# A change to a kernel

A Trainium2 kernel in raw Bass. Each change is traced through the code before it is run; then its result is given, and at the end why.

## The inputs

The reference program's inputs, by name, type and shape:

~~~text
x: float32 [6250, 256]
src: int32 [100000]
dst: int32 [100000]
edge_weight: float32 [100000]
L0_mix_W_qk: float32 [2, 256, 256]
L0_mix_b_qk: float32 [2, 256]
L0_mix_W_v: float32 [256, 256]
L0_mix_b_v: float32 [256]
L0_mix_gamma: float32 [256]
L0_mix_beta: float32 [256]
L0_ffn_gamma: float32 [256]
L0_ffn_beta: float32 [256]
L0_ffn_Wr: float32 [256, 8]
L0_ffn_br: float32 [8]
L0_ffn_W1: float32 [8, 256, 512]
L0_ffn_b1: float32 [8, 512]
L0_ffn_W2: float32 [8, 512, 256]
L0_ffn_b2: float32 [8, 256]
~~~

## The kernel

This version passes the check below. Parts that the changes do not touch are left out, as marked.

~~~python
from contextlib import ExitStack
import concourse.bass as bass
from concourse import mybir
F32 = mybir.dt.float32
BF16 = mybir.dt.bfloat16
I32 = mybir.dt.int32
U32 = mybir.dt.uint32
ALU = mybir.AluOpType
ACT = mybir.ActivationFunctionType
AX_X = mybir.AxisListType.X
P = 128
PI = 3.141592653589793
# ... lines 13 to 16 left out
def gnn_layer(nc, x, src, dst, edge_weight, W_qk, b_qk, W_v, b_v, bn_gamma, bn_beta,
              gamma, beta, Wr, br, W1, b1, W2, b2, out):
    N, D = x.shape
    NE = src.shape[0]
    NX, _, H = W1.shape
    KB = D // P
# ... lines 23 to 34 left out
    G = 3
# ... lines 36 to 54 left out
    LEVELS = 6
    NEWT = 2 * LEVELS
# ... lines 57 to 65 left out
    DC = D + 2 * NX + 2
    AVG = D + 2 * NX
# ... lines 68 to 73 left out
    with ctx:
# ... lines 75 to 134 left out
        chunk = Carve(R1)
        turned_rows = chunk(KB, G * P)
        assert chunk.at <= early_rows.at
        chunk.at = early_rows.at
# ... lines 139 to 146 left out
        last16 = chunk(G, dt=BF16)
# ... lines 148 to 155 left out
        Wc = chunk(G, P)
        Jt = chunk(G, P)
        chunk.at += (4 - G) * 14 * P
        at_both = chunk.at
        Both = chunk(G, D)
        chunk.at = at_both + 4 * D
        Bmat = chunk(G, D)
        Rt = chunk(G, D, dt=BF16)
        STm = chunk(G, D)
        GT = chunk(G, KB * P)
# ... lines 166 to 172 stand in the diff
        events_r = found_at(RC, BK * REC)
        events_h = found_at(HC, BK * HREC)
# ... lines 175 to 178 left out
        found_at.at = at_pick
        past_h, mask_h, picked_h = found_at(HC, BK + 1), found_at(HC, BK), found_at(HC, HREC, BK)
        assert found_at.at <= at_both
        found_at.at = at_pick
# ... lines 183 to 185 left out
        found_at.at = at_both
# ... lines 187 to 189 left out
        w_lo, w_hi, t_of, t_at, not_t, rank, is_pair, second, valid, ahead_by, span, same, both_in, factor_of, cos_of, sin_of, sign_of, less_of = [found_at(NCH) for _ in range(18)]
# ... lines 191 to 193 left out
        wk, wv, Pacc, wq, wqT, bn = [soft(KB, D) for _ in range(6)]
        bvB = soft(D)
        addrow = Pacc.rearrange("p k d -> p (k d)")[:, 0:DC]
        addhi = Pacc.rearrange("p k d -> p (k d)")[:, DC:DC + DC // 2].bitcast(BF16)
        turned0 = soft(KB, D)
# ... lines 199 to 210 left out
        before = tabled(CK * P)
# ... lines 212 to 241 left out
        ident = sb("ident", [P, P])
# ... lines 243 to 245 left out
        ones = sb("ones", [P, P])
# ... lines 247 to 273 left out
        flush = sb("flush", [P, 2, KB])
        calm = sb("calm", [P, 2, KB])
        seen = sb("seen", [P, 2, G])
        found = sb("found", [P, G])
        Mrot = sb("Mrot", [P, KB, D])
        comb = sb("comb", [P, KB, DC])
        small = sb("small", [P, 16])
        unread = sb("unread", [P, 8])
        bq_c = sb("bq_c", [P, KB])
# ... lines 283 to 286 left out
        bet_c = sb("bet_c", [P, KB])
        wr_s = sb("wr_s", [P, KB, NX])
        wrg = sb("wrg", [P, KB, NX])
        add_c = sb("add_c", [P, KB])
        stdv = sb("stdv", [P, NT])
        brB = sb("brB", [P, NX])
        b1c = sb("b1c", [P, NX, H // P])
        addparts = sb("addparts", [96, DC], BF16)
# ... lines 295 to 303 left out
        n_groups_i = sb("n_groups_i", [1, 1], I32)
# ... lines 305 to 346 left out
        bank = [twin_banks[i // 2][:, 512 * (i % 2):512 * (i % 2) + 512] for i in range(8)]
# ... lines 348 to 351 left out
        TB, apV, misc = bank[4], bank[5], bank[7]
        apM = [bank[6][:, 0:D], bank[5][:, D:2 * D]]
        S = {}
        for n in ("const consts tables edges keys_loaded bias_k wload xld0a xld0b xld1 xld2 xld3 xld4 xld5 xld_tail sines dve act pool pe ends_in "
                  "xn_ready xT_psum xT_done keys_psum ebias_ready exp_done exT_psum exT_done "
                  "mix_psum mix_acc LT_psum o1_psum W_done o2_psum Y_done Jt_own Lleft_own V_psum V_done M_psum M_done "
                  "blk_seen rows_in pos_seen recs_in found_own flds_own flds_ready taken Ot_ready scaled_rows TB_psum marks_ready Lready B_ready GT_psum GT_done Rt_ready ST_ready Y_ready D_psum D_done "
                  "incl_out ends_out angles_done rstd_ready ngroups combT_ok comb_pe comb_dve setup_own wrg_ok x2_psum x2_done "
                  "std_need squared std_done scl_ready z_ready msk_ready rank_psum slot_ready "
# ... lines 361 to 367 stand in the diff
            return nc.Fori(lo, hi, engines=bass.OrderedEngineSet([eng.engine]), head_slot={eng.engine: 0})
        def chain(eng, s):
# ... lines 370 to 379 left out
        def settle(eng):
            eng.sem_inc(S["dve_settled"] if eng is nc.vector else S["pool_settled"], 1)
        def parts_of(v):
            return v[0:EVEN], v[EVEN:EP]
        def bcast_row(ap, n):
            return ap.rearrange("(a n) -> a n", a=1).broadcast_to([P, n])
# ... lines 386 to 391 left out
        HIST, BASES, PAIR_SUMS, TURNED, ROW, BACK, TURNED_BACK, OVERS, U_A, U_B, SWAPPED = range(1, 12)
        ROWS_OF, FULL_ROWS, HISTORY, SCALES, FLUSHED = range(1, 6)
# ... lines 394 to 400 stand in the diff
            return HK if g < HG else RK
        def cells_of(g):
# ... lines 403 to 410 left out
        def cells_view(span):
            g0, g1, _ = span
# ... lines 413 to 450 left out
        def _(sp):
# ... lines 452 to 464 left out
            for dstt, s in ((hi_raw.bitcast(I32), src), (hj_raw.bitcast(I32), dst), (h_theta, edge_weight)):
                sp.dma_start(dstt, s[0:HP * HL].rearrange("(p l) -> p l", p=HP)).then_inc(S["edges_h"], 16)
# ... lines 467 to 473 left out
            sp.dma_start(wr_s[:, :, :], Wr.rearrange("(k p) e -> p k e", p=P)).then_inc(S["wload"], 16)
# ... lines 475 to 482 left out
            sp.dma_start(erec_d[NE:NE + 2 * P, :].rearrange("(p l) r -> p (l r)", l=2), padrec[:, :]).then_inc(S["erec_out"], 16)
            sp.dma_start(hrec_d[HP * HL:HP * HL + BK, :].rearrange("(o l) r -> o (l r)", o=1), zrow[0:1, 0:BK * HREC]).then_inc(S["hrec_out"], 16)
            sp.wait_ge(S["sines"], 4)
            for into, out_of in zip(parts_of(erec_d[0:NE, :].rearrange("(p l) r -> p (l r)", p=EP)), parts_of(erec.rearrange("p l r -> p (l r)"))):
                sp.dma_start(into, out_of).then_inc(S["erec_out"], 16)
            sp.wait_ge(S["edge_dve"], HEADED)
            sp.wait_ge(S["edge_pool"], HEADS)
            sp.dma_start(hrec_d[0:HP * HL, :].rearrange("(p l) r -> p (l r)", p=HP), hrec.rearrange("p l r -> p (l r)")).then_inc(S["hrec_out"], 16)
            sp.dma_start(incl_d[NB:NB + 1, :], zrow[0:1, 0:BL]).then_inc(S["incl_out"], 16)
            sp.wait_ge(S["edge_pool"], NUMBERS_OUT)
# ... lines 493 to 497 left out
            sp.dma_start(ends, ends_d.rearrange("a b -> (a b)").rearrange("(o n) -> o n", o=1).broadcast_to([P, NB])).then_inc(S["ends_in"], 16)
# ... lines 499 to 502 left out
            sp.wait_ge(S["erec_out"], 48)
            sp.wait_ge(S["hrec_out"], 32)
# ... lines 505 to 556 left out
        def _(pool):
# ... lines 558 to 635 left out
            pool.sem_inc(S["edge_pool"], 1)
# ... lines 637 to 640 left out
            pool.sem_inc(S["edge_pool"], 1)
# ... lines 642 to 644 left out
            pool.sem_inc(S["edge_pool"], 1)
            link(TSp(hrec[:, :, 0], h_incl, sums4[0:HP, 1:2], 1.0, ALU.add, ALU.mult))
            pool.sem_inc(S["edge_pool"], 1)
# ... lines 648 to 658 left out
            def gather_recs(k):
                pool.wait_ge(S["idx_set"], k + 2)
                settle(pool)
                for g in range(G):
                    nc.gpsimd.indirect_dma_start(
                        out=recs[:, g, :], out_offset=None, in_=erec_d,
                        in_offset=bass.IndirectOffsetOnAxis(ap=idx[:, 1, g:g + 1], axis=0)).then_inc(S["recs_in"], 16)
            def gather_pairs():
# ... lines 667 to 671 left out
                TSp(idx[:, 1, :], found[:, :], 0.5, None, ALU.mult).then_inc(S["idx_set"], 1)
                gather_recs(0)
            def gather_steps(k):
                pool.wait_ge(S["flds_own"], k * PERF)
                settle(pool)
                TSp(idx[:, 1, :], rawpos[:, :], float(NE), None, ALU.min).then_inc(S["idx_set"], 1)
                gather_recs(k)
# ... lines 679 to 683 left out
            def gather_head():
                for c in range(HC):
                    nc.gpsimd.indirect_dma_start(
                        out=events_h[:, c, :], out_offset=None, in_=hrec_d.rearrange("(b l) r -> b (l r)", l=BK),
                        in_offset=bass.IndirectOffsetOnAxis(ap=block_of[:, c:c + 1], axis=0)).then_inc(S["ev3"], 16)
            def fields(k):
# ... lines 690 to 695 left out
                pool.wait_ge(S["recs_in"], k * (16 * G) + 16 * G)
# ... lines 697 to 740 left out
            pool.wait_ge(S["erec_out"], 48)
# ... lines 742 to 746 left out
            pool.wait_ge(S["hrec_out"], 32)
# ... lines 748 to 751 left out
            pool.sem_inc(S["edge_pool"], 1)
# ... lines 753 to 758 left out
            pool.sem_inc(S["edge_pool"], 1)
# ... lines 760 to 764 left out
            gather_steps(1)
            fields(1)
# ... lines 767 to 772 left out
            nc.gpsimd.tensor_scalar(ident2, ident[:, :], 2.0, None, ALU.mult)
            nc.gpsimd.memset(STm[:, :, :], 0.0).then_inc(S["empty_group"], 1)
# ... lines 775 to 787 stand in the diff
                part = addparts[32 * i:32 * i + 1, :]
                pl(nc.gpsimd.tensor_copy(addhi, addrow))
                pl(nc.gpsimd.tensor_copy(part, addhi[32 * i:32 * i + 1, :]))
# ... lines 791 to 796 stand in the diff
                    out=send_d, out_offset=bass.IndirectOffsetOnAxis(ap=slot_all[0:r, t, c:c + 1], axis=0),
                    in_=row_all[0:r, t, :], in_offset=None).then_inc(S["next_sent" if c else "top_sent"], 16)
# ... lines 799 to 803 left out
            def send_back(i, b, into):
                pool.wait_ge(S["y_done"], i + 3)
                settle(pool)
# ... lines 807 to 854 left out
        def _(act):
            eps, eps_sq = small[:, 0:1], small[:, 12:13]
            act.wait_ge(S["consts"], 1)
            def deviations(i):
                act.wait_ge(S["xstats_ok"], i + 1)
# ... lines 860 to 882 left out
            def turned_in(q):
                W, at = width(q), tile_at(q) * P
                act.wait_ge(S["xT_psum"], q + 1)
                if tile_at(q) * P + W > LATE_COL and q:
                    act.wait_ge(S["edge_pe"], HIST)
# ... lines 888 to 961 left out
            act.wait_ge(S["edge_pool"], HEAD_ANGLES)
# ... lines 963 to 987 left out
            act.wait_ge(S["edge_pool"], REST_ANGLES)
# ... lines 989 to 994 left out
            def onehot_rows(c, m):
# ... lines 996 to 998 left out
                if c >= RING:
                    act.wait_ge(S["T_psum"], c - RING + 1)
                nc.scalar.activation(onehot[:, c % RING, :], col0[:, :], ACT.Abs, bias=not_t[:, c:c + 1]).then_inc(S["abs_own"], 1)
                act.wait_ge(S["abs_own"], m)
                nc.scalar.activation(onehot[:, c % RING, :], onehot[:, c % RING, :], ACT.Relu, bias=1.0, scale=-1.0).then_inc(S["onehot_ok"], 1)
            def turned_back(into, done):
                act.wait_ge(S["pe"], done)
                nc.scalar.activation(into, TB.rearrange("p (a b) -> p a b", a=KB), ACT.Copy).then_inc(S["act"], 1)
# ... lines 1007 to 1016 left out
            act.wait_ge(S["lamstats_ok"], 1)
            nc.scalar.activation(small[:, 4:6], mvl[:, :, 1], ACT.Sqrt, bias=eps).then_inc(S["act"], 1)
            act.wait_ge(S["lamstats_ok"], 2)
            for kb in range(KB):
                last = nc.scalar.activation(bn[:, kb, :], lam[:, kb, :], ACT.Identity, bias=small[:, 10 + kb:11 + kb], scale=small[:, 8 + kb:9 + kb])
            last.then_inc(S["bn_ok"], 1)
            act.wait_ge(S["ngroups"], 1)
            n = act.value_load(n_groups_i[0:1, 0:1], min_val=1, max_val=4 * NE)
            def apply_v(k, g):
                act.wait_ge(S["V_psum"], k * G + (g + 1))
                nc.scalar.activation(Vs[:, :], apV[:, 0:D], ACT.Copy).then_inc(S["V_done"], 1)
            def moved_GT(k):
                for h, gs in enumerate(HALVES):
                    act.wait_ge(S["GT_psum"], k * 2 + (h + 1))
                    nc.scalar.activation(GT[:, gs[0]:gs[-1] + 1, :], gb[h][:, 0:len(gs), :], ACT.Copy).then_inc(S["GT_done"], 1)
            def better(k, lv):
                into = Yt if lv < LEVELS - 1 else Jt
                d = reach(lv)
                if lv == LEVELS - 1:
                    act.wait_ge(S["Jt_own"], k + 1)
                for hf, gs in enumerate(HALVES):
                    act.wait_ge(S["o2_psum"], k * NEWT + (2 * lv + hf + 1))
                    nc.scalar.activation(into[0:P - d, gs[0]:gs[-1] + 1, d:P], o2[hf][0:P - d, 0:len(gs), d:P], ACT.Copy).then_inc(S["Y_done"], 1)
            def left_of_L(k):
                act.wait_ge(S["Lready"], k + 1)
                nc.scalar.activation(Lleft[:, :, :], LmI[:, :, 0:P // 2], ACT.Copy).then_inc(S["Lleft_own"], 1)
            def inverse_so_far(k):
                act.wait_ge(S["Y_done"], k * NEWT + (2 * LEVELS))
                nc.scalar.activation(Jt[:, :, :], Yt[:, :, :], ACT.Copy).then_inc(S["Jt_own"], 1)
# ... lines 1046 to 1052 stand in the diff
                for g in gs:
                    last = nc.scalar.activation(into[:, g, :], ones_[:, g, :], ACT.Copy, scale=by[:, g:g + 1])
# ... lines 1055 to 1061 stand in the diff
            act.sem_inc(S["Y_done"], 2)
# ... lines 1063 to 1078 stand in the diff
                better(k, 4)
# ... lines 1080 to 1092 stand in the diff
                at = first_tile(q)
                dev = row_all[0:r, at:at + nt, DEV]
                for t in range(at, at + nt):
# ... lines 1096 to 1153 left out
        def _(dve):
# ... lines 1155 to 1158 left out
            own = chain(dve, S["dve_own"])
# ... lines 1160 to 1176 left out
            tail_stats().then_inc(S["xstats_ok"], 1)
            scales(0)
            row_stats("xld0a", 0, 4).then_inc(S["xstats_ok"], 1)
            scales(1)
            row_stats("xld0b", 4, 8).then_inc(S["xstats_ok"], 1)
# ... lines 1182 to 1186 left out
            def maxima(q):
# ... lines 1188 to 1190 left out
                nc.vector.reduce_max(grp_m[:, :], twin_banks[1][:, :].rearrange("p (b n) -> p b n", b=KB)[:, :, 0:W], AX_X).then_inc(S["dve"], 1)
# ... lines 1192 to 1219 left out
                nc.vector.tensor_tensor_scan(incl, in_i, in_j, 0.0, ALU.add, ALU.add).then_inc(S["edge_dve"], 1)
# ... lines 1221 to 1235 left out
                nc.vector.tensor_tensor_scan(h_incl, ones[0:HP, 0:1].broadcast_to([HP, HL]), h_last, 0.0, ALU.mult, ALU.add).then_inc(S["edge_dve"], 1)
            def take_counts():
                dve.wait_ge(S["pe"], 1)
                nc.vector.tensor_copy(sums4[:, :], misc[:, 0:4]).then_inc(S["edge_dve"], 1)
# ... lines 1240 to 1251 left out
                TT(hist_lo[h], by_block(ends_lo, h * half_c, (h + 1) * half_c, P), over_tiles(col16[0:EP, 0:P], half_c), ALU.is_equal).then_inc(S["edge_dve"], 1)
# ... lines 1253 to 1256 left out
                TT(head_hi, by_block(ends_hi16, PB, PB + PH, HC, HP), over_tiles(col16[0:HP, 0:HC], PH), ALU.is_equal).then_inc(S["edge_dve"], 1)
            def take_hist():
                dve.wait_ge(S["edge_pe"], HIST)
                nc.vector.tensor_copy(counted[:, :], misc[:, P:P + NCH]).then_inc(S["edge_dve"], 1)
# ... lines 1261 to 1293 left out
                nc.vector.tensor_tensor_scan(hrec[:, :, 4], h_prod, h_b, 0.0, ALU.mult, ALU.add).then_inc(S["edge_dve"], 1)
            def take_pairs():
                dve.wait_ge(S["edge_pe"], PAIR_SUMS)
                nc.vector.tensor_copy(sums3[:, :], misc[:, 4:7]).then_inc(S["edge_dve"], 1)
# ... lines 1298 to 1314 left out
                    dve.sem_inc(S["edge_dve"], 1)
# ... lines 1316 to 1343 left out
                dve.sem_inc(S["edge_dve"], 1)
# ... lines 1345 to 1361 left out
                nc.vector.tensor_tensor_scan(pair_T, ones[0:NCH, 0:1].broadcast_to([NCH, P]), misc[0:NCH, P:2 * P], 0.0, ALU.mult, ALU.add).then_inc(S["edge_dve"], 1)
# ... lines 1363 to 1371 left out
                dve.sem_inc(S["edge_dve"], 1)
# ... lines 1373 to 1387 left out
            row_stats("xld1", 8, 16).then_inc(S["xstats_ok"], 1)
# ... lines 1389 to 1395 left out
            row_stats("xld3", 24, 32).then_inc(S["xstats_ok"], 1)
# ... lines 1397 to 1406 left out
            row_stats("xld5", 40, 48).then_inc(S["xstats_ok"], 1)
# ... lines 1408 to 1421 left out
            def done(k, i, ins):
                ins.then_inc(S["hits_own"], 1)
                dve.wait_ge(S["hits_own"], k * PER + i)
# ... lines 1425 to 1456 left out
            def find_last(k):
                dve.wait_ge(S["D_psum"], k + 1)
                STT(lastw, misc[:, G * KB:G * KB + G], 0.0, single, ALU.is_equal, ALU.mult).then_inc(S["swap_ready"], 1)
            def first_guess(k):
                dve.wait_ge(S["LT_psum"], k + 1)
                at_least(dve, S["Jt_own"], k)
                at_least(dve, S["o2_psum"], k * NEWT)
                TT(Yt[:, :, :], TB[:, 0:G * P].rearrange("p (g n) -> p g n", g=G),
                   ident2.rearrange("p (a n) -> p a n", a=1).broadcast_to([P, G, P]), ALU.add).then_inc(S["Y_ready"], 1)
            def swap(k):
                dve.wait_ge(S["swap_ready"], k + 1)
                dve.wait_ge(S["ST_ready"], k + 1)
                for dst_, s_ in ((c_t, tgt), (c_o, oth), (c_cs, csb), (c_co, cob), (c_last, lastw), (c_cz, cz)):
                    nc.vector.tensor_copy(dst_, s_)
                nc.vector.tensor_copy(last16, lastw).then_inc(S["swapped"], 1)
                dve.wait_ge(S["swapped"], k + 1)
            def factor(k, lv):
                for hf, gs in enumerate(HALVES):
                    dve.wait_ge(S["o1_psum"], k * NEWT + (2 * lv + hf + 1))
                    w = P - reach(lv)
                    TT(Wc[:, gs[0]:gs[-1] + 1, 0:w], o1[hf][:, 0:len(gs), 0:w], over_tiles(ident2[:, 0:w], len(gs)),
                       ALU.add).then_inc(S["W_done"], 1)
# ... lines 1479 to 1486 left out
            def rows_read(k):
                dve.wait_ge(S["scaled_rows"], k * 4 + 4)
                TT(Both[:, :, D - 1], Both[:, :, D - 1], c_cz, ALU.add).then_inc(S["Bsum_own"], 1)
                dve.wait_ge(S["Bsum_own"], k + 1)
                TT(Bmat[:, :, :], Bmat[:, :, :], Both[:, :, :], ALU.add).then_inc(S["B_ready"], 1)
            def apply_m(k, g):
                for kb in range(KB):
                    dve.wait_ge(S["M_psum"], k * (2 * G) + (2 * g + kb + 1))
# ... lines 1495 to 1501 stand in the diff
            def rank_rows(c):
                g, i = c // CK, c % CK
                n = (i + 1) * P
                at = i * (i + 1) // 2 * P
                dve.wait_ge(S["row_psum"], g + 1)
                STT(matched[:, g % 2, at:at + n], bank[5 + g % 2][:, 0:n], t_of[:, c:c + 1], before[:, CK * P - n:CK * P], ALU.is_equal, ALU.mult,
                    accum_out=rank[:, c:c + 1]).then_inc(S["rank_own"], 1)
            def onehot_rows(c):
                if c >= RING:
                    dve.wait_ge(S["T_psum"], c - RING + 1)
                TS(onehot[:, c % RING, :], col1b, t_of[:, c:c + 1], None, ALU.is_equal).then_inc(S["onehot_dve"], 1)
            def place_events(c):
                K = ranks_of(c // CK)
                dve.wait_ge(S["rank_own"], c + 1)
                if c >= RING_P:
                    dve.wait_ge(S["T_psum"], c - RING_P + 1)
                STT(placed[:, c % RING_P, 2:2 + WIDE * K].rearrange("p (w k) -> p w k", w=WIDE), over_tiles(col0[:, 0:K], WIDE), rank[:, c:c + 1],
                    parts[:, c, :].rearrange("p (w a) -> p w a", a=1).broadcast_to([P, WIDE, K]), ALU.is_equal, ALU.mult).then_inc(S["placed_ok"], 1)
            def build_composites():
                tl = el
                dve.wait_ge(S["T_psum"], NCH)
# ... lines 1523 to 1533 left out
                nc.vector.tensor_reduce(bad[:, 5:6], over.rearrange("p b g -> p (b g)"), AX_X, ALU.add).then_inc(S["pair_dve"], 1)
# ... lines 1535 to 1549 left out
                last.then_inc(S["pair_dve"], 1)
                dve.wait_ge(S["edge_pe"], OVERS)
                tl(nc.vector.tensor_reduce(bad[:, 7:8], bank[6][:, 0:KB], AX_X, ALU.add))
                tl(TT(bad[:, 7:8], bad[:, 7:8], bad[:, 0:1], ALU.add))
# ... lines 1554 to 1559 stand in the diff
                for kb in range(KB):
                    last = nc.vector.bn_stats(lamstats[:, kb, :], lam[:, kb, :])
# ... lines 1562 to 1564 left out
                last.then_inc(S["lamstats_ok"], 1)
# ... lines 1566 to 1578 left out
                dve.wait_ge(S["edge_pe"], U_A)
# ... lines 1580 to 1584 left out
                dve.wait_ge(S["edge_pe"], U_B)
# ... lines 1586 to 1590 left out
                TT(bn_shift, bn_shift, bnb_c[:, :], ALU.add).then_inc(S["lamstats_ok"], 1)
                dve.sem_inc(S["pair_dve"], 1)
                TT(mixab[:, 0, :], cs, ab[:, :, 1], ALU.mult)
                tl(TT(cs, cs, ab[:, :, 0], ALU.mult))
                dve.wait_ge(S["edge_pe"], SWAPPED)
# ... lines 1596 to 1601 left out
                nc.vector.tensor_copy(flush[:, 0, :], hist3[:, :, 0, STEPS])
                tl(nc.vector.tensor_copy(flush[:, 1, :], hist3[:, :, 1, STEPS]))
                tl(nc.vector.copy_predicated(flush[:, :, :].rearrange("p a k -> p (a k)"), slow.broadcast_to([P, 2 * KB]), calm[:, :, :].rearrange("p a k -> p (a k)")))
                dve.sem_inc(S["pair_dve"], 1)
            mix_step(NG12 - 2)
            for kb in range(KB):
                last = nc.vector.tensor_copy(Mrot[:, kb, kb * P:(kb + 1) * P], ident[:, :])
            last.then_inc(S["M_ready"], 1)
            dve.wait_ge(S["wload"], 16 * 10)
# ... lines 1611 to 1616 stand in the diff
            event_rows()
            mix_step(NG12)
# ... lines 1619 to 1639 left out
            for c in range(NCH):
# ... lines 1641 to 1648 left out
                if c == 26:
# ... lines 1650 to 1656 left out
                    last.then_inc(S["pair_dve"], 1)
# ... lines 1658 to 1661 left out
            build_L(0)
            dve.wait_ge(S["M_ready"], 1)
# ... lines 1664 to 1671 stand in the diff
                factor(k, 0)
                swap(k)
# ... lines 1674 to 1732 stand in the diff
            nc.vector.memset(ohb[:, :, :], 0.0)
            nc.vector.memset(topd[:, :], 0.0)
# ... lines 1735 to 1738 left out
            xl = own
# ... lines 1740 to 1743 left out
            def mark(name, ins):
                own.n[0] += 1
                ins.then_inc(S["dve_own"], 1)
                at_own[name] = own.n[0]
            def after_own(name):
                dve.wait_ge(S["dve_own"], at_own[name])
# ... lines 1750 to 1957 left out
        def _(pe):
# ... lines 1959 to 2001 left out
            def histogram():
# ... lines 2003 to 2008 left out
                last.then_inc(S["edge_pe"], 1)
            def bases():
# ... lines 2011 to 2013 left out
                mm(misc[:, 3 * P:3 * P + NCH], ones[:, :], counted[:, :], start=True, stop=True).then_inc(S["edge_pe"], 1)
            def pair_totals():
# ... lines 2016 to 2018 left out
                last.then_inc(S["edge_pe"], 1)
            def turn_factors():
                pe.wait_ge(S["edge_dve"], GAM_IN)
                mm(misc[0:NCH, 0:P], factor_of, ident[:, :], start=True, stop=True)
                mm(misc[0:NCH, P:2 * P], is_pair, ident[:, :], start=True, stop=True).then_inc(S["edge_pe"], 1)
            def chunk_totals():
                pe.wait_ge(S["edge_dve"], SCANNED)
                mm(misc[0:1, 2 * P:2 * P + NCH], gam_T[:, P - 1:P], ident[0:NCH, 0:NCH], start=True, stop=True)
                mm(misc[0:NCH, 2 * P + NCH:2 * P + NCH + 1], tri[0:NCH, 0:NCH], pair_T[:, P - 1:P], start=True, stop=True).then_inc(S["edge_pe"], 1)
            def chunk_starts():
                pe.wait_ge(S["edge_dve"], CARRIED)
                mm(misc[0:NCH, 2 * P + NCH + 1:2 * P + NCH + 2], gam_row[0:1, 0:NCH], ones[0:1, 0:1], start=True, stop=True).then_inc(S["edge_pe"], 1)
            def turn_back():
                pe.wait_ge(S["edge_dve"], RESCALED)
                mm(misc[:, 3 * P:3 * P + NCH], gam_T, ident[0:NCH, 0:NCH], start=True, stop=True)
                mm(misc[:, 3 * P + NCH:3 * P + 2 * NCH], pair_T, ident[0:NCH, 0:NCH], start=True, stop=True).then_inc(S["edge_pe"], 1)
# ... lines 2035 to 2063 left out
            def apply_v(k, g):
                pe.wait_ge(S["M_done"], k * G + (g + 1))
                pe.wait_ge(S["GT_done"], k * 2 + (g // 2 + 1))
                for kb in range(KB):
                    last = mm(apV[:, 0:D], GT[:, g, kb * P:(kb + 1) * P], Mrot[:, kb, :], start=(kb == 0), stop=(kb == KB - 1))
                last.then_inc(S["V_psum"], 1)
            def apply_m(k, g):
# ... lines 2071 to 2077 stand in the diff
                pe.wait_ge(S["Lready"], k + 1)
                for g in range(G):
                    last = tr(TB[:, g * P:(g + 1) * P], LmI[:, g, :], ident[:, :])
# ... lines 2081 to 2085 left out
                last.then_inc(S["D_psum"], 1)
            def count_writes(k):
# ... lines 2088 to 2101 stand in the diff
                    if g == HALVES[g // 2][-1]:
                        last.then_inc(S["GT_psum"], 1)
            def residual(k, lv):
                for hf in range(2):
                    if lv == 0:
                        pe.wait_ge(S["Y_ready"], k + 1)
                    else:
                        pe.wait_ge(S["Y_done"], k * NEWT + (2 * lv + hf + 1))
# ... lines 2110 to 2116 left out
            def better(k, lv):
                for hf in range(2):
                    pe.wait_ge(S["W_done"], k * NEWT + (2 * lv + hf + 1))
                    if lv == 0:
                        pe.wait_ge(S["Y_done"], k * NEWT + (hf + 1))
                    d = reach(lv)
                    for g in HALVES[hf]:
                        last = mm(o2[hf][0:P - d, g % 2, d:P], Wc[:, g, 0:P - d], Yt[:, g, d:P], start=True, stop=True)
                    last.then_inc(S["o2_psum"], 1)
# ... lines 2126 to 2128 left out
            def spread_rows(g):
                if g == 0:
                    pe.wait_ge(S["edge_dve"], GAM_IN)
                if g >= 2:
                    pe.wait_ge(S["rank_own"], CK * (g - 1))
# ... lines 2134 to 2136 left out
                last.then_inc(S["row_psum"], 1)
            def put_events(c):
# ... lines 2139 to 2141 left out
                pe.wait_ge(S["placed_ok"], c + 1)
                pe.wait_ge(S["onehot_dve"] if by_vector(c) else S["onehot_ok"], (c + 1) // 4 if by_vector(c) else c + 1 - c // 4)
# ... lines 2144 to 2146 left out
                last.then_inc(S["T_psum"], 1)
# ... lines 2148 to 2152 left out
            def values():
                pe.wait_ge(S["act"], P_MOVED)
                pe.wait_ge(S["rank_own"], NCH)
                for db in range(KB):
                    for kb in range(KB):
                        last = mm(bank[5][:, db * D:(db + 1) * D], PT[:, kb, db * P:(db + 1) * P], wv[:, kb, :],
                                  start=(kb == 0), stop=(kb == KB - 1))
                last.then_inc(S["pe"], 1)
# ... lines 2161 to 2183 stand in the diff
                for kb in range(KB):
                    last = mm(bank[1][:, rb * D:(rb + 1) * D], bn[:, kb, rb * P:(rb + 1) * P], wqT[:, kb, :],
# ... lines 2186 to 2203 left out
            values()
            pe.wait_ge(S["pair_dve"], FULL_ROWS)
# ... lines 2206 to 2212 stand in the diff
                    for kb in range(KB):
                        last = mm(bank[2 + h][:, (g % 2) * 3 * HS:(g % 2 + 1) * 3 * HS].rearrange("p (w k) -> p w k", w=3),
                                  turned_rows[:, kb, g * P:(g + 1) * P], hist3[:, kb, :, 0:HS], start=(kb == 0), stop=(kb == KB - 1))
                last.then_inc(S["edge_pe"], 1)
# ... lines 2217 to 2264 stand in the diff
                    last = tr(TB[:, b * D + a * P:b * D + (a + 1) * P], turned0[:, a, b * P:(b + 1) * P], ident[:, :])
            last.then_inc(S["comb_pe"], 1)
            for ib in range(KB):
                for a in range(KB):
                    last = mm(bank[6][:, ib * NX:(ib + 1) * NX], turned0[:, a, ib * P:(ib + 1) * P], comb[:, a, D + NX:AVG],
# ... lines 2270 to 2276 stand in the diff
                if j > 2:
                    pe.wait_ge(S["x2_done"], j - 2)
                for t in range(2 * h, min(2 * h + 2, nt)):
                    into = sums[j % 3][0:r, t % 2, :]
                    mm(into, onesb[0:96, 0:r], addparts[:, :], start=True, stop=False)
                    for kb in range(KB):
                        at = (first_tile(q) + t) * P
                        last = mm(into, xnT[:, kb, at:at + r], comb[:, kb, :], start=False, stop=(kb == KB - 1))
# ... lines 2285 to 2369 left out
~~~

## The check

Each version is built for the chip and then run in the instruction-level simulator with its race detector on. The run must end, and the outputs must be finite and agree with the reference within bounds. A version can fail by a data race, a semaphore race, a deadlock, NaN or inf, wrong values, a read of memory that it has not written, or a refusal by the build. The simulator fills memory that was never written with NaN and refuses most reads of bytes that still belong to an earlier tile. The race detector takes semaphore waits and drains, with what follows from them, as order. Queue order serves between TensorE's matmuls and transposes, except in the row-tile case below; on another engine it does not order a compute instruction's write after an earlier compute instruction's read, whatever the distance. It also counts as data races, when nothing orders them, two engines on one PSUM bank and 32-partition quadrant, reads included; two matmuls from different row tiles of one tiling mode into one bank and quadrant; and two Pool instructions in which different Q7 cores both read or both write the same 16 partitions, the cores being counted from each operand's start partition. A wait on an engine's compute instruction covers its earlier compute instructions. Most reads of SBUF or PSUM bytes last written under another tensor's name are refused, padding included.

## Change 1, to the kernel above

~~~diff
--- before.py
+++ after.py
@@ -166,7 +166,7 @@
         Vs = chunk(D)
         ident2 = chunk(P)
         col0b = chunk(D, dt=BF16)
-        PT, base_T = [chunk(KB, D) for _ in range(2)]
+        PT = chunk(KB, D)
         lam = R1[:, at_both - KB * D:at_both].rearrange("p (k d) -> p k d", k=KB)
         found_at = Carve(R1)
         found_at.at = 3 * 4 * D
@@ -361,7 +361,7 @@
                   "w_loaded bias_loaded ends_ready pads0 pads1 zeros_out entry_ready entry_psum tiles_ready top_sent next_sent gates_ok xt0 xt1 xm0 xm1 dest_ready back_own "
                   "xmT_psum xmT_done w1_own b1_loaded h_psum hT_done y_psum y_done ysc0 ysc1 "
                   "first0 first1 mixed u_done t_done wexp_need wexp_done "
-                  "ev0 ev1 ev2 ev3 abs_own onehot_ok onehot_dve row_psum rank_own placed_ok T_psum Bsum_own xstats_ok pn_ok pT_ok lamstats_ok bn_ok hits_own M_ready comb_moved addrow_ok addparts_ok parts_made dve_settled pool_settled idx_set dve_own edge_dve edge_pool edge_pe pair_dve edges_h erec_out hrec_out empty_group swap_ready swapped").split():
+                  "ev0 ev1 ev2 ev3 abs_own onehot_ok onehot_dve row_psum rank_own placed_ok T_psum Bsum_own xstats_ok writes_seen lamstats_ok bn_ok hits_own M_ready comb_moved addrow_ok addparts_ok parts_made dve_settled pool_settled idx_set dve_own edge_dve edge_pool edge_pe pair_dve edges_h erec_out hrec_out empty_group swap_ready swapped").split():
             S[n] = sem("s_" + n)
         block = ctx.enter_context(nc.Block())
         def loop(eng, lo, hi):
@@ -394,7 +394,7 @@
         PERF, ANGLES = 15, 9
         TOTALS, P_TURNED, VALUES, WQ_TURNED, ROW_ADDED, LOGIT_ADDED, BASE = range(1, 8)
         P_MOVED, WQ_MOVED, LAM_ROOTS = range(7, 10)
-        AT_SUMS, AT_ADD, AT_LOGITS = 480, 496, 500
+        AT_SUMS, AT_ADD, AT_LOGITS = 256, 272, 276
         LATE_COL = 3584
         half_c = PB // 2
         def ranks_of(g):
@@ -775,13 +775,6 @@
             pool.wait_ge(S["empty_group"], 1)
             pool.sem_inc(S["B_ready"], 1)
             gather_steps(2)
-            pool.wait_ge(S["ngroups"], 1)
-            n = pool.value_load(n_groups_i[0:1, 0:1], min_val=1, max_val=4 * NE)
-            with loop(pool, 0, n) as k:
-                fields(k + 2)
-                gather_steps(k + 3)
-            pool.wait_ge(S["recs_in"], n * (16 * G) + 3 * 16 * G)
-            settle(pool)
             pool.wait_ge(S["addrow_ok"], 1)
             pl = chain(pool, S["addparts_ok"])
             for i in range(3):
@@ -791,6 +784,13 @@
                 if i < 2:
                     pl(TTp(addrow, addrow, addhi, ALU.subtract))
             pool.sem_inc(S["parts_made"], 1)
+            pool.wait_ge(S["ngroups"], 1)
+            n = pool.value_load(n_groups_i[0:1, 0:1], min_val=1, max_val=4 * NE)
+            with loop(pool, 0, n) as k:
+                fields(k + 2)
+                gather_steps(k + 3)
+            pool.wait_ge(S["recs_in"], n * (16 * G) + 3 * 16 * G)
+            settle(pool)
             def send_row(t, c):
                 r = P if t < FULL else TAIL
                 nc.gpsimd.indirect_dma_start(
@@ -1046,7 +1046,7 @@
             def scaled(k, which, gs):
                 act.wait_ge(S["Ot_ready" if which else "Rt_ready"], k + 1)
                 if which == 0:
-                    act.wait_ge(S["GT_psum"], k * 2 + 2)
+                    act.wait_ge(S["M_done"], k * G + 1)
                 else:
                     act.wait_ge(S["B_ready"], k + 1)
                 into, ones_, by = ((Bmat, Rt, c_cs), (Both, Ot, c_co))[which]
@@ -1055,7 +1055,7 @@
                 last.then_inc(S["scaled_rows"], 1)
             def last_writes(k):
                 act.wait_ge(S["Rt_ready"], k + 1)
-                act.wait_ge(S["M_psum"], k * (2 * G) + 2 * G)
+                act.wait_ge(S["M_done"], k * G + 1)
                 for g in range(G):
                     last = nc.scalar.activation(STm[:, g, :], Rt[:, g, :], ACT.Copy, scale=c_last[:, g:g + 1])
                 last.then_inc(S["ST_ready"], 1)
@@ -1063,16 +1063,12 @@
             act.wait_ge(S["empty_group"], 1)
             act.sem_inc(S["ST_ready"], 1)
             with loop(act, 0, n) as k:
-                moved_GT(k)
                 left_of_L(k)
                 better(k, 0)
-                apply_v(k, 0)
                 scaled(k, 0, (0, 1))
                 better(k, 1)
-                apply_v(k, 1)
                 scaled(k, 0, HALVES[1])
                 better(k, 2)
-                apply_v(k, 2)
                 scaled(k, 1, (0, 1))
                 better(k, 3)
                 scaled(k, 1, HALVES[1])
@@ -1080,13 +1076,11 @@
                 inverse_so_far(k)
                 last_writes(k)
                 better(k, 5)
+                moved_GT(k)
+                apply_v(k, 0)
                 pair_angles(k + 2)
-            moved_GT(n)
-            apply_v(n, 0)
-            apply_v(n, 1)
-            act.wait_ge(S["pe"], BASE)
-            nc.scalar.activation(base_T, bank[1].rearrange("p (a b) -> p a b", a=KB), ACT.Copy).then_inc(S["comb_moved"], 1)
-            apply_v(n, 2)
+                apply_v(k, 1)
+                apply_v(k, 2)
             table_of(ACT.Sqrt)
             def norms(q, nt=4, r=P):
                 act.wait_ge(S["std_need"], q + 1)
@@ -1495,7 +1489,8 @@
                     last = STT(Mrot[:, kb, :], Mrot[:, kb, :], keep[:, g, kb:kb + 1], apM[kb], ALU.mult, ALU.add)
                 last.then_inc(S["M_done"], 1)
             def kept(k):
-                dve.wait_ge(S["M_done"], k * G + (G + 1))
+                dve.wait_ge(S["writes_seen"], k + 1)
+                dve.wait_ge(S["M_done"], k * G + 1)
                 TS(keep[:, :, :], misc[:, 0:G * KB].rearrange("p (g k) -> p g k", g=G), -1.0, 1.0, ALU.mult,
                    ALU.add).then_inc(S["D_done"], 1)
                 dve.wait_ge(S["D_done"], k + 1)
@@ -1554,6 +1549,7 @@
                 tl(TS(bad[:, 8:9], bad[:, 7:8], 0.5, None, ALU.is_gt))
                 TS(n_groups_i[:, :], bad[0:1, 8:9], float(RAWS), 1.0, ALU.mult, ALU.add).then_inc(S["ngroups"], 1)
                 dve.wait_ge(S["pe"], VALUES)
+                nc.vector.memset(addrow[:, D + NX:DC], 0.0)
                 for kb in range(KB):
                     last = STT(lam[:, kb, :], bank[5][:, kb * D:(kb + 1) * D], rsum[:, kb:kb + 1], bvB[:, :], ALU.mult, ALU.add)
                 tl(last)
@@ -1611,6 +1607,8 @@
             for kb in range(KB):
                 last = TS(wrg[:, kb, :], wr_s[:, kb, :], gam_c[:, kb:kb + 1], None, ALU.mult)
             last.then_inc(S["wrg_ok"], 1)
+            nc.vector.memset(comb[:, :, AVG:DC], 0.0)
+            nc.vector.memset(addparts[:, :], 0.0)
             dve.wait_ge(S["xn_ready"], NG12 + 1)
             pick_head()
             mix_step(NG12 - 1)
@@ -1664,8 +1662,20 @@
             dve.wait_ge(S["mix_acc"], NG12 + 1)
             dve.sem_inc(S["M_done"], 1)
             dve.wait_ge(S["empty_group"], 1)
+            dve.wait_ge(S["pe"], ROW_ADDED)
+            nc.vector.tensor_copy(add_c[:, :], bank[6][:, AT_ADD:AT_ADD + KB])
+            TT(brB[:, :], bank[6][:, AT_SUMS + NX:AT_SUMS + 2 * NX], brB[:, :], ALU.add)
+            nc.vector.tensor_copy(addrow[:, 0:D], bank[6][:, 0:D])
+            for kb in range(KB):
+                last = STT(comb[:, kb, D + NX:AVG], bank[6][:, AT_SUMS:AT_SUMS + NX], -1.0 / D, wrg[:, kb, :], ALU.mult, ALU.add)
+            last.then_inc(S["setup_own"], 1)
             first_guess(0)
+            dve.wait_ge(S["setup_own"], 1)
+            own(nc.vector.tensor_reduce(addrow[:, AVG:AVG + 1], addrow[:, 0:D], AX_X, ALU.add))
+            TS(addrow[:, AVG:AVG + 1], addrow[:, AVG:AVG + 1], 1.0 / D, None, ALU.mult)
             find_last(0)
+            dve.wait_ge(S["pe"], LOGIT_ADDED)
+            nc.vector.tensor_copy(addrow[:, D:D + NX], bank[6][:, AT_LOGITS:AT_LOGITS + NX]).then_inc(S["addrow_ok"], 1)
             n = dve.value_load(n_groups_i[0:1, 0:1], min_val=1, max_val=4 * NE)
             with loop(dve, 0, n) as k:
                 k1 = k + 1
@@ -1674,59 +1684,40 @@
                 take_fields(k1)
                 targets_rows(k)
                 other_rows(k)
+                factor(k, 1)
                 find_hits(k1, (0, 1))
-                factor(k, 1)
-                apply_m(k, 0)
+                factor(k, 2)
                 find_hits(k1, HALVES[1])
-                factor(k, 2)
+                factor(k, 3)
                 find_latest(k1)
-                apply_m(k, 1)
-                factor(k, 3)
+                factor(k, 4)
+                rows_read(k)
+                factor(k, 5)
+                kept(k)
                 mark_latest(k1)
-                apply_m(k, 2)
-                factor(k, 4)
                 own_reads(k1)
                 other_part(k1)
                 build_L(k1)
-                factor(k, 5)
-                rows_read(k)
+                apply_m(k, 0)
+                first_guess(k1)
                 find_last(k1)
-                kept(k)
-                first_guess(k1)
-            pl = own
-            pl(nc.vector.memset(comb[:, :, AVG:DC], 0.0))
-            nc.vector.memset(addparts[:, :], 0.0)
-            nc.vector.memset(addrow[:, D + NX:DC], 0.0)
-            dve.wait_ge(S["pe"], ROW_ADDED)
-            nc.vector.tensor_copy(add_c[:, :], misc[:, AT_ADD:AT_ADD + KB])
-            TT(brB[:, :], misc[:, AT_SUMS + NX:AT_SUMS + 2 * NX], brB[:, :], ALU.add)
-            nc.vector.tensor_copy(addrow[:, 0:D], misc[:, P:P + D])
+                apply_m(k, 1)
+                apply_m(k, 2)
+            dve.wait_ge(S["M_done"], n * G + 1)
             for kb in range(KB):
-                last = STT(comb[:, kb, D + NX:AVG], misc[:, AT_SUMS:AT_SUMS + NX], -1.0 / D, wrg[:, kb, :], ALU.mult, ALU.add)
-            last.then_inc(S["setup_own"], 1)
-            dve.wait_ge(S["setup_own"], 1)
-            pl(nc.vector.tensor_reduce(addrow[:, AVG:AVG + 1], addrow[:, 0:D], AX_X, ALU.add))
-            pl(TS(addrow[:, AVG:AVG + 1], addrow[:, AVG:AVG + 1], 1.0 / D, None, ALU.mult))
-            apply_m(n, 0)
-            dve.wait_ge(S["pe"], LOGIT_ADDED)
-            nc.vector.tensor_copy(addrow[:, D:D + NX], misc[:, AT_LOGITS:AT_LOGITS + NX]).then_inc(S["addrow_ok"], 1)
-            apply_m(n, 1)
-            dve.wait_ge(S["comb_moved"], 1)
-            TT(base_T[:, :, D - 1], base_T[:, :, D - 1], flush[:, 1, :], ALU.add).then_inc(S["comb_dve"], 1)
-            apply_m(n, 2)
+                last = TS(Mrot[:, kb, :], Mrot[:, kb, :], flush[:, 0, kb:kb + 1], None, ALU.mult)
+            own(last)
+            own(TT(Mrot[:, :, D - 1], Mrot[:, :, D - 1], flush[:, 1, :], ALU.add))
             dve.wait_ge(S["recs_in"], n * (16 * G) + 3 * 16 * G)
             dve.wait_ge(S["flds_ready"], n + 2)
             dve.wait_ge(S["Y_ready"], n + 1)
-            dve.wait_ge(S["comb_dve"], 1)
-            dve.wait_ge(S["M_done"], n * G + (G + 1))
-            for kb in range(KB):
-                last = STT(turned0[:, kb, :], Mrot[:, kb, :], flush[:, 0, kb:kb + 1], base_T[:, kb, :], ALU.mult, ALU.add)
-            last.then_inc(S["combT_ok"], 1)
+            dve.wait_ge(S["pe"], BASE)
+            TT(turned0, bank[1].rearrange("p (a b) -> p a b", a=KB), Mrot[:, :, :], ALU.add).then_inc(S["combT_ok"], 1)
             dve.wait_ge(S["comb_pe"], 1)
             for kb in range(KB):
                 last = STT(comb[:, kb, 0:D], TB[:, kb * D:(kb + 1) * D], 1.0, zrow[:, 0:D], ALU.mult, ALU.add, accum_out=csum[:, kb:kb + 1])
             last.then_inc(S["comb_dve"], 1)
-            dve.wait_ge(S["comb_dve"], 2)
+            dve.wait_ge(S["comb_dve"], 1)
             TS(comb[:, :, AVG], csum[:, :], 1.0 / D, None, ALU.mult)
             dve.wait_ge(S["comb_pe"], 2)
             nc.vector.tensor_copy(comb[:, :, D:D + NX], bank[6][:, 0:KB * NX].rearrange("p (a e) -> p a e", a=KB)).then_inc(S["comb_dve"], 1)
@@ -2071,7 +2062,7 @@
                 pe.wait_ge(S["V_done"], k * G + (g + 1))
                 if g == 0:
                     pe.wait_ge(S["GT_done"], k * 2 + 2)
-                    pe.wait_ge(S["ST_ready"], k + 1)
+                    pe.wait_ge(S["ST_ready"], k + 2)
                 for rb in range(KB):
                     mm(apM[rb], STm[:, g, rb * P:(rb + 1) * P], Vs[:, :], start=True, stop=True).then_inc(S["M_psum"], 1)
             def turn_L(k):
@@ -2088,14 +2079,15 @@
                 pe.wait_ge(S["Rt_ready"], k + 1)
                 for g in range(G):
                     for kb in range(KB):
-                        mm(misc[:, g * KB + kb:g * KB + kb + 1], Rt[:, g, kb * P:(kb + 1) * P], last16[:, g:g + 1],
-                           start=True, stop=True)
+                        last = mm(misc[:, g * KB + kb:g * KB + kb + 1], Rt[:, g, kb * P:(kb + 1) * P], last16[:, g:g + 1],
+                                  start=True, stop=True)
+                last.then_inc(S["writes_seen"], 1)
             def transform(k):
                 pe.wait_ge(S["M_done"], k * G + 1)
-                pe.wait_ge(S["B_ready"], k + 1)
+                pe.wait_ge(S["B_ready"], k + 2)
                 for g in range(G):
                     if g % 2 == 0:
-                        pe.wait_ge(S["Y_done"], k * NEWT + (g // 2 + 1))
+                        pe.wait_ge(S["Y_done"], k * NEWT + (NEWT + g // 2 + 1))
                     for kb in range(KB):
                         last = mm(gb[g // 2][:, g % 2, kb * P:(kb + 1) * P], Bmat[:, g, kb * P:(kb + 1) * P], Jt[:, g, :],
                                   start=True, stop=True)
@@ -2161,23 +2153,23 @@
             def router_sums():
                 pe.wait_ge(S["wrg_ok"], 1)
                 for kb in range(KB):
-                    mm(misc[:, AT_SUMS:AT_SUMS + NX], ones[:, :], wrg[:, kb, :], start=(kb == 0), stop=(kb == KB - 1))
+                    mm(bank[6][:, AT_SUMS:AT_SUMS + NX], ones[:, :], wrg[:, kb, :], start=(kb == 0), stop=(kb == KB - 1))
                 for kb in range(KB):
-                    mm(misc[:, AT_SUMS + NX:AT_SUMS + 2 * NX], bet_c[:, kb:kb + 1].broadcast_to([P, P]), wr_s[:, kb, :], start=(kb == 0), stop=(kb == KB - 1))
+                    mm(bank[6][:, AT_SUMS + NX:AT_SUMS + 2 * NX], bet_c[:, kb:kb + 1].broadcast_to([P, P]), wr_s[:, kb, :], start=(kb == 0), stop=(kb == KB - 1))
             def added_row():
                 pe.wait_ge(S["bn_ok"], 1)
                 for kb in range(KB):
-                    mm(misc[:, P:P + D], bq_c[:, kb:kb + 1].broadcast_to([P, P]), bn[:, kb, :],
+                    mm(bank[6][:, 0:D], bq_c[:, kb:kb + 1].broadcast_to([P, P]), bn[:, kb, :],
                        start=(kb == 0), stop=(kb == KB - 1))
                 for rb in range(KB):
                     for kb in range(KB):
-                        last = mm(misc[:, AT_ADD + rb:AT_ADD + rb + 1], bn[:, kb, rb * P:(rb + 1) * P], bq_c[:, kb:kb + 1],
+                        last = mm(bank[6][:, AT_ADD + rb:AT_ADD + rb + 1], bn[:, kb, rb * P:(rb + 1) * P], bq_c[:, kb:kb + 1],
                                   start=(kb == 0), stop=(kb == KB - 1))
                 last.then_inc(S["pe"], 1)
             def added_logits():
                 pe.wait_ge(S["setup_own"], 1)
                 for a in range(KB):
-                    last = mm(misc[:, AT_LOGITS:AT_LOGITS + NX], add_c[:, a:a + 1].broadcast_to([P, P]), comb[:, a, D + NX:AVG],
+                    last = mm(bank[6][:, AT_LOGITS:AT_LOGITS + NX], add_c[:, a:a + 1].broadcast_to([P, P]), comb[:, a, D + NX:AVG],
                               start=(a == 0), stop=(a == KB - 1))
                 last.then_inc(S["pe"], 1)
             def base_rows(rb):
@@ -2206,7 +2198,6 @@
             mm(bank[6][:, 0:KB], ones[:, :], bad[:, 5:7], start=True, stop=True).then_inc(S["edge_pe"], 1)
             turn_weights(wq)
             pe.wait_ge(S["pair_dve"], ROWS_OF)
-            router_sums()
             pe.wait_ge(S["pair_dve"], HISTORY)
             for h in range(2):
                 for g in HALVES[h]:
@@ -2217,48 +2208,42 @@
             pe.wait_ge(S["pair_dve"], SCALES)
             mm(bank[5][:, 0:2 * G], swapper[:, :], ab[:, :, :].rearrange("p g w -> p (g w)"), start=True, stop=True).then_inc(S["edge_pe"], 1)
             pe.wait_ge(S["ngroups"], 1)
+            router_sums()
             for _ in range(6):
                 mm(bank[6][:, 0:P], ident[:, :], ident[:, :], start=True, stop=True)
             added_row()
             turn_L(0)
             count_later(0)
+            added_logits()
             n = pe.value_load(n_groups_i[0:1, 0:1], min_val=1, max_val=4 * NE)
             with loop(pe, 0, n) as k:
-                transform(k)
                 residual(k, 0)
                 spread_targets(k + 1)
                 better(k, 0)
-                apply_v(k, 0)
                 residual(k, 1)
-                apply_m(k, 0)
                 better(k, 1)
                 residual(k, 2)
-                apply_v(k, 1)
                 better(k, 2)
-                apply_m(k, 1)
                 residual(k, 3)
-                apply_v(k, 2)
                 better(k, 3)
-                apply_m(k, 2)
                 residual(k, 4)
                 better(k, 4)
                 residual(k, 5)
                 count_writes(k)
+                better(k, 5)
+                transform(k)
+                apply_v(k, 0)
+                apply_m(k, 0)
                 count_later(k + 1)
                 turn_L(k + 1)
-                better(k, 5)
-            transform(n)
-            apply_v(n, 0)
-            added_logits()
-            apply_m(n, 0)
+                apply_v(k, 1)
+                apply_m(k, 1)
+                apply_v(k, 2)
+                apply_m(k, 2)
             base_rows(0)
-            apply_v(n, 1)
-            apply_m(n, 1)
             base_rows(1).then_inc(S["pe"], 1)
-            apply_v(n, 2)
-            apply_m(n, 2)
-            for _ in range(10):
-                mm(TB[:, 0:P], ident[:, :], ident[:, :], start=True, stop=True)
+            for _ in range(3):
+                mm(bank[0][:, 0:P], ident[:, :], ident[:, :], start=True, stop=True)
             pe.wait_ge(S["combT_ok"], 1)
             for a in range(KB):
                 for b in range(KB):
@@ -2270,7 +2255,7 @@
                               start=(a == 0), stop=(a == KB - 1))
             last.then_inc(S["comb_pe"], 1)
             pe.wait_ge(S["parts_made"], 1)
-            pe.wait_ge(S["comb_dve"], 3)
+            pe.wait_ge(S["comb_dve"], 2)
             def sum_pe(q, h):
                 nt, r = group(q)
                 j = half_of(q, h)
~~~

### Trace

1. Hunks in order.
- `base_T` leaves the chunk carve of R1.
- Semaphores `pn_ok`, `pT_ok` go and `writes_seen` comes.
- `AT_SUMS, AT_ADD, AT_LOGITS` become 256, 272, 276.
- Pool: the `addparts` block moves before its loop.
- ACT: `scaled(k, 0)` and `last_writes` wait on `M_done`. `moved_GT` and `apply_v` move to the end of the body. The tail pass and the `base_T` copy go.
- DVE: `kept` waits on `writes_seen` and `M_done`. Memsets of `addrow`, `comb`, `addparts` move early, and the added-row work moves before the loop. The body is reordered. The tail scales `Mrot` in place and adds bank 1. `comb_dve` waits drop by one.
- PE: `apply_m` waits `ST_ready` k+2, and `transform` waits `B_ready` k+2 and `Y_done` one NEWT later. `count_writes` increments `writes_seen`. Router sums, added row and logits move from `misc` (bank 7) to bank 6. The body is reordered, `base_rows` comes after the loop, and warm-up matmuls go to bank 0.

2. Inverse counts. `act.sem_inc(S["Y_done"], 2)` gives 2, and each body adds 12. At k=0, `better(0,5)` gives 13 and 14. `transform(0)` waits 12+0+0+1=13 for g=0 and 14 for g=2. At k=5 the waits are 73 and 74, and the value reaches 2+60+11=73, then 74. `inverse_so_far(0)` waits 12, reached after `better(0,4)`. These agree.

3. Row counts. Pool adds one to `B_ready`, so `rows_read(0)` gives 2 and `transform(0)` waits 2. ACT adds one to `ST_ready`, so `last_writes(0)` gives 2 and `apply_m(0,0)` waits 2. For the last k=n-1 both waits are n+1 and both values reach n+1. `M_done` starts at 1; `apply_v(k,g)` waits 3k+g+1, which is the preceding DVE `apply_m`. After the loop `n * G + 1` is met exactly.

4. Can the new body deadlock? PE `residual(k,0)` needs `Y_ready` k+1 from `first_guess(k)`, one body earlier or before the loop. ACT's `scaled(k,0,(0,1))` needs `Rt_ready`, issued by DVE before `factor(k,1)`, and `M_done` 3k+1 from the previous body. DVE `rows_read(k)` waits `scaled_rows` 4k+4. The fourth increment follows ACT `better(k,3)`, which needs only `factor(k,3)`. `factor(k,5)` needs ACT `better(k,4)`. `kept(k)` needs `count_writes(k)`, which PE issues before `better(k,5)`. At the end, DVE `apply_m(k,0)` precedes `first_guess(k1)`, and PE issues `apply_m(k,0)`, then `count_later`, then `turn_L`. `apply_v(k,1)` then needs `M_done` 3k+2, already produced. ACT takes `pair_angles(k + 2)` between V copies; it depends on Pool's `fields(k + 2)`, whose printed wait is for gathered records. No printed cycle exists.

5. Does Pool's earlier `addrow_ok` wait block anyone? DVE produces it before its loop, after `find_last(0)` and `LOGIT_ADDED`. PE issues `turn_L(0)`, `count_later(0)`, `added_logits()`, and `setup_own` comes before DVE's `first_guess(0)`. Pool has already run `fields(1)` and `gather_steps(2)`. The tick order on `pe` is ROW_ADDED 5, LOGIT_ADDED 6, BASE 7, in issue order. Closed.

6. Bank 6 before the loop. DVE reads the OVERS result before incrementing `ngroups`, and `router_sums()` now follows `pe.wait_ge(S["ngroups"], 1)`. Columns are 0:256, 256:272, 272:274, 276:284 for KB=2 and NX=8, so they are disjoint. Each accumulation closes before another starts. The Trainium skill's PSUM page says `first_mm` clears bits, not data, so finished sums survive later starts in the bank. `added_logits` waits `setup_own`, which covers all DVE reads of the added row. Could PE `apply_m(0,0)` then write bank 6 under the DVE copy? It follows `transform(0)`, which waits `B_ready` 2 from `rows_read(0)`, a DVE instruction later than that copy. Closed.

7. Bank 5 in the loop. `apV` and `apM[1]` share it. PE `apply_m` waits `V_done`, after ACT's read; the next `apply_v` waits `M_done`, after DVE's read. ACT's next read waits `V_psum` behind that, so the two readers are also apart.

8. Bank 7. `count_writes(k)` writes columns 0:6. The preceding DVE reads, `kept(k-1)` and `find_last(k)`, come before `factor(k,4)`, on which PE has depended. `kept(k)` reads after `writes_seen` k+1. Can `count_later(k+1)` write the bank during that read? `better(k,5)` proves only `factor(k,5)`, which is before `kept(k)`. The deciding wait of `count_later` is left out. `mark_latest(k1)` now comes after `kept(k)`, so a wait on its marks would cover `kept`, which itself waits `D_done`; a wait on something earlier would not. This remains the weakest point.

9. Banks of `gb`, left out. If they coincide with `o2`, `transform` waits `Y_done` for that half, after ACT's read. If with `o1`, `W_done` was awaited by `better(k,5)`. The next body's residual follows `apply_v(k,2)`, which awaited `GT_done` 2k+2. Every such assignment closes. Whether the unseen lines of `residual` hold a `GT_done` wait cannot be read; nothing printed implies one.

10. SBUF reuse. Could `Bmat` be rewritten under `transform(k-1)`? `M_done` 3k+1 follows `M_psum`, and PE issued those matmuls after the transform; the TensorE page states matmuls complete in program order. The same chain covers `STm`, `GT` and `Jt`. `Vs` is covered through `M_done` and `V_psum`. `last16` is rewritten by `swap(k)` after `kept(k-1)` saw `writes_seen` k. `Yt` is rewritten by `first_guess(k1)` after `o2_psum` 12(k+1) and `Jt_own` k+1. `keep` is rewritten after `M_done` 3k+1. ACT's first write of `Bmat` also follows `empty_group`, which covers Pool, and `Rt_ready`, which covers DVE.

11. `addrow` is in `Pacc`. Its memset follows `VALUES`, tick 3, later than `P_TURNED`, tick 2, so PE's transposes have finished. The columns 264:274 are set, then 0:256, 272 and 256:264 are filled, so every cell is written. `setup_own` orders the reduce, `own` orders the scaling, and `addrow_ok` covers it for Pool. The `addparts` memset precedes the same increment. `addhi` occupies words 274:411 of 512, and each Pool step is chained. The layout of `soft` is unseen; no printed loop buffer comes from it.

12. Tail. `Mrot` is scaled by `flush[:, 0]`, then column D-1 gets `flush[:, 1]`, each followed by an `own` wait. Adding bank 1 gives the same sum as before. `TT` has one PSUM input, which the PSUM page allows. `base_rows` writes bank 1 after all loop readers have passed `W_done` and `GT_done`. The warm-ups are in bank 0, another bank. `comb_dve` reaches 1 at `csum` and 2 at the logits copy; PE waits 2. The removed empty pass contributed nothing, and all n groups are now applied within their own body.

13. Names. No printed line uses `base_T`, `pn_ok` or `pT_ok` after the change, and the carve only shrinks.

14. Forecast: counts, order and arithmetic agree throughout. The riskiest new access is the read of bank 7 in `kept(k)` before `count_later(k + 1)`. The printed closure is the placing of `mark_latest(k1)` after it, with the exact wait unseen. The riskiest fully visible one is the early use of bank 6, closed by `pe.wait_ge(S["B_ready"], k + 2)`. A pass is expected.

Verdict before the run: it passes the check (chance of passing: 79 in 100).

### Result

The version failed with a data race.

~~~text
RaceCondition: Serialization hazard (Pool instruction with Q7 core 2 reading SBUF partitions 32-47 then Pool instruction with Q7 core 0 reading SBUF partitions 32-47): the earlier instruction completes at semaphore $145 >= 144 and engine Pool has only waited for $145 >= 96 when the current instruction issues; two Q7 cores both reading, or both writing, the same 16 SBUF partitions at the same time can corrupt data and hang the Pool engine (seen on trn2 hardware). Make the Pool engine wait for the earlier instruction's completion before it issues the current one.
Earlier instruction:
I-1002 :  PL DMACopy out=[dt.float32@R1_set+1858:[[12838, 128], [1, 4]]] in=[dt.float32@erec_d_set:[[4, 100256], [1, 4]], dt.uint32@R1_set+2377:[[12838, 128], [1, 1]], R[Pool_last_index_1000]] queue=qPoolDynamic mode=Copy oob_is_err=True cce_op=AluOpType.bypass single_packet=False ant_dge_precooked=False  update:S[s_recs_in]+=16
Current instruction:
I-1012 :  PL TensorCopy wait:S[s_addparts_ok]>=4 out=[dt.bfloat16@addparts_set+8768:[[274, 1], [1, 274]]] in=[dt.bfloat16@R4_set+451108:[[13824, 1], [1, 274]]]  update:S[s_addparts_ok]++1
~~~

## Trying a fix

The earlier instruction is a record gather. `gather_recs(0)`, `(1)` and `(2)` each add 3 * 16 = 48 to `recs_in`, so I-1002, completing at 144, is the last gather of `gather_steps(2)`; Pool had waited only for the 96 of `fields(1)`. The current instruction is the copy of `addhi[32:33]` into `addparts` at i=1, which waits for `addparts_ok` 4. Counted from start partition 32, core 0 reads partitions 32-47, which the gather reads with core 2. The old code ran this block after the loop and its `recs_in` wait; the change moved the block ahead of both. The repair can supply a Pool wait for 144 before the block. One wait there covers i=1 and the same slip at partition 64. The later wait still guards the loop's last gathers.

~~~diff
--- before.py
+++ after.py
@@ -776,4 +776,5 @@
             pool.sem_inc(S["B_ready"], 1)
             gather_steps(2)
+            pool.wait_ge(S["recs_in"], 3 * 16 * G)
             pool.wait_ge(S["addrow_ok"], 1)
             pl = chain(pool, S["addparts_ok"])
~~~

All nine gathers issued by then sum to exactly 144, so the wait is reachable and needs no other engine. `fields(2)` asks for the same count next, and the loop's later increments are issued after the wait. The chained `pl` steps likely leave no copy in flight when the loop starts. No space or count changes. What remains is a second fault that this one hid, chiefly bank 7 between `kept(k)` and `count_later(k + 1)`, whose wait is left out. Chance of passing: 84 in 100.

The patched version passed the check.

The run confirms that a Pool wait for 144 is enough, under this check and not on a chip. It cures the fault: the two reads are now ordered. The order is slightly wider than needed, since the i = 0 copies touch each block with its own core, so their overlap with the round-2 gathers is given up. A wait before the i = 1 `part` copy would be narrower. The forecast's doubt about `count_later` rested on left-out lines.

## Why change 1 failed

The deciding rule is in the check and in the message: two Pool instructions in which different Q7 cores read the same 16 partitions need a completion wait between them, the cores being counted from each operand's start partition. A full-height instruction and a one-row copy starting at partition 32 or 64 therefore disagree about the core. Before the change, `pool.wait_ge(S["recs_in"], n * (16 * G) + 3 * 16 * G)` stood before the block and protected it.

A chip is at risk too: this two-core hazard is real on trn2.

The trace in hindsight. Step 5 stopped short. It asked only whether `addrow_ok` could block Pool, and its answer to that holds. It wrote "Pool has already run `fields(1)` and `gather_steps(2)`", which is true of issuing the gathers, but no step counted their completion. Step 11 then relied on "each Pool step is chained"; the chain orders the block's own steps through `addparts_ok` and does not cover a DMA that signals `recs_in`. Step 14 was therefore wrong to say that "counts, order and arithmetic agree throughout" and to expect a pass, since its two riskiest places did not include the Pool block.

The increments in `gather_recs`, the wait in `fields` and the copy's source `addhi[32 * i:32 * i + 1, :]` were all printed. Step 1 noted that the block moved before the loop, but not that it left the full `recs_in` wait behind.

Step 8's doubt about `count_later(k + 1)` concerns bank 7, which the message does not name. The patched version leaves those lines as they are and passed the check.

To carry over. When a change brings together two Pool instructions, compute or indirect gather, whose operands start at different partitions, map both instructions' Q7 cores onto 16-partition blocks. Where one block, check that Pool's waits or an explicit drain cover the earlier instruction's completion; for a wait on a gather that is its semaphore's count with every gather in flight on that semaphore included. A wait on another engine's signal need not supply it.
